# A change to a kernel

A Trainium2 kernel in raw Bass. Each change is traced through the code before it is run; then its result is given, and at the end why.

## The inputs

The reference program's inputs, by name, type and shape:

~~~text
x: float32 [16, 100, 128]
ctx_1024: float32 [16, 1444, 128]
mask_BxSxS2_ik0: int32 [16, 100, 1444]
mask_Bx1x1xS2_ik0: int32 [16, 1, 1, 1444]
L0_xattn_W: float32 [128, 128]
L0_xattn_b: float32 [128]
L0_ffn_routers: float32 [4, 128, 16]
L0_ffn_W1: float32 [16, 128, 512]
L0_ffn_W2: float32 [16, 512, 128]
L1_xattn_wq: float32 [128, 128]
L1_xattn_bq: float32 [128]
L1_xattn_wk: float32 [128, 128]
L1_xattn_bk: float32 [128]
L1_xattn_wv: float32 [128, 128]
L1_xattn_bv: float32 [128]
L1_xattn_wo: float32 [128, 128]
L1_xattn_bo: float32 [128]
L1_ffn_W_r: float32 [128, 128]
L1_ffn_W_k: float32 [128, 128]
L1_ffn_W_v: float32 [128, 128]
L1_ffn_mu_r: float32 [128]
L1_ffn_mu_k: float32 [128]
L2_xattn_wq: float32 [128, 128]
L2_xattn_bq: float32 [128]
L2_xattn_wk: float32 [128, 128]
L2_xattn_bk: float32 [128]
L2_xattn_wv: float32 [128, 128]
L2_xattn_bv: float32 [128]
L2_xattn_wo: float32 [128, 128]
L2_xattn_bo: float32 [128]
L2_ffn_router_w: float32 [128, 64]
L2_ffn_router_b: float32 [64]
L2_ffn_w1: float32 [64, 128, 32]
L2_ffn_b1: float32 [64, 32]
L2_ffn_w2: float32 [64, 32, 128]
L2_ffn_b2: float32 [64, 128]
L2_ffn_sw1: float32 [2, 128, 256]
L2_ffn_sb1: float32 [2, 256]
L2_ffn_sw2: float32 [2, 256, 128]
L2_ffn_sb2: float32 [2, 128]
L3_xattn_Wq: float32 [128, 128]
L3_xattn_bq: float32 [128]
L3_xattn_Wkv: float32 [128, 256]
L3_xattn_bkv: float32 [256]
L3_xattn_Wproj: float32 [128, 128]
L3_xattn_bproj: float32 [128]
L3_xattn_gq: float32 [8]
L3_xattn_gk: float32 [8]
L3_ffn_Wg: float32 [128, 8]
L3_ffn_W1: float32 [8, 128, 512]
L3_ffn_b1: float32 [8, 512]
L3_ffn_W2: float32 [8, 512, 128]
L3_ffn_b2: float32 [8, 128]
~~~

## The kernel

This version passes the check below. Parts that the changes do not touch are left out, as marked.

~~~python
from contextlib import ExitStack
import concourse.bass as bass
from concourse import mybir
F32 = mybir.dt.float32
F32R = mybir.dt.float32r
I32 = mybir.dt.int32
U32 = mybir.dt.uint32
ALU = mybir.AluOpType
ACT = mybir.ActivationFunctionType
X = mybir.AxisListType.X
B, SQ, D = 16, 100, 128
SK = 1444
NT = B * SQ
KT = (SK + 127) // 128
KLAST = SK - 128 * (KT - 1)
H, HD = 16, 8
GH = 4
GROUPS = H // GH
GQ = GH * SQ
TG = 4
BG = B // TG
NTG = NT // TG
# ... lines 23 to 40 left out
    def __init__(self, eng, sem, per=0):
        self.eng, self.sem, self.per, self.base, self.n = eng, sem, per, 0, 0
# ... lines 43 to 45 left out
    def done(self, ins):
        ins.then_inc(self.sem, 1)
        self.n += 1
        self.eng.wait_ge(self.sem, self.base + self.n)
class Scope:
# ... lines 51 to 61 left out
    def sb(self, name, shape, dtype=F32):
        return self.stack.enter_context(self.nc.sbuf_tensor(f"{self.tag}_{name}", shape, dtype))
# ... lines 64 to 68 left out
    def sems(self, names):
        return [self.sem(n) for n in names.split()]
# ... lines 71 to 75 left out
        block = c.block()
        @block.sync
        def _(sp):
            sp.dma_start(k.x[:, :, :], ins["x"].rearrange("b q d -> q b d")).then_inc(x_in, 16)
            sp.wait_ge(x_in, 16)
# ... lines 81 to 112 left out
        def _(dve):
            dve.wait_ge(made, 1)
            ch = Chain(dve, made)
            ch.n = 1
            ch.done(dve.tensor_reduce(k.groupmask[:, :], k.headmask[:, :].rearrange("p (g j) -> p j g", j=GH), X, ALU.add))
            ch.done(dve.tensor_reduce(k.first[:, :], k.inhead[:, :, :], X, ALU.add))
            ch.done(dve.tensor_scalar(k.negident[:, :], k.ident[0:H, 0:H], -1.0, None, ALU.mult))
# ... lines 120 to 128 left out
        block = c.block()
        if loads is not None:
            @block.sync
            def _(sp):
                loads(sp)
        @block.vector
        def _(dve):
            ch = Chain(dve, step)
            for h, s in enumerate(halves):
                ch.done(dve.tensor_reduce(total[:, s], k.x[:, s, :], X, ALU.add))
                ch.done(dve.tensor_scalar(mean[:, s], total[:, s], 1.0 / D, None, ALU.mult))
                dve.tensor_tensor(centred[:, s, :], k.x[:, s, :],
                                  mean[:, s].unsqueeze(2).to_broadcast([SQ, B // 2, D]), ALU.subtract).then_inc(centred_ready, 1)
            for h, s in enumerate(halves):
                dve.wait_ge(squared, h + 1)
                ch.done(dve.tensor_reduce(spread[:, s], square[:, s, :], X, ALU.add))
                dve.tensor_scalar(var[:, s], spread[:, s], 1.0 / D, 1e-5, ALU.mult, ALU.add).then_inc(var_ready, 1)
            for h, s in enumerate(halves):
                dve.wait_ge(std_ready, h + 1)
                ch.done(dve.reciprocal(inv[:, s], std[:, s]))
                for g in range(h * TG // 2, (h + 1) * TG // 2):
                    s = slice(g * BG, (g + 1) * BG)
                    dve.tensor_tensor(square[:, s, :], centred[:, s, :],
                                      inv[:, s].unsqueeze(2).to_broadcast([SQ, BG, D]), ALU.mult).then_inc(xn_ready, 1)
        @block.tensor
        def _(pe):
            for g in range(TG):
                pe.wait_ge(xn_ready, g + 1)
                for j in range(BG):
                    last = pe.transpose(turned[:, g, j * SQ:(j + 1) * SQ], square[:, g * BG + j, :], k.ident[0:SQ, 0:SQ])
                last.then_inc(turned_ready, 1)
        @block.scalar
        def _(act):
            act.preload_act_table(ACT.Sqrt)
            for h, s in enumerate(halves):
                act.wait_ge(centred_ready, h + 1)
                act.activation(square[:, s, :], centred[:, s, :], ACT.Square).then_inc(squared, 1)
            for h, s in enumerate(halves):
                act.wait_ge(var_ready, h + 1)
                act.activation(std[:, s], var[:, s], ACT.Sqrt).then_inc(std_ready, 1)
            for g in range(TG):
                act.wait_ge(turned_ready, g + 1)
                act.copy(k.xnT[:, g * NTG:(g + 1) * NTG], turned[:, g, 0:NTG]).then_inc(copied, 1)
def l0_attention(nc, k, m, ins):
    with Scope(nc, "l0a") as c:
        w = c.sb("w", [128, D])
        bias = c.sb("b", [128, 1])
# ... lines 176 to 180 left out
        qT = c.sb("qT", [128, B, SQ])
# ... lines 182 to 187 left out
        probs = c.sb("probs", [SQ, 2, SK])
# ... lines 189 to 193 left out
        py = c.ps("py", [128, 2, 512])
# ... lines 195 to 199 left out
        q1_ready, scored, masked, maxed, exped, turned, kept, outed, added, step = c.sems(
            "q1_ready scored masked maxed exped turned kept outed added step")
        block = c.block()
# ... lines 203 to 284 left out
        def _(act):
# ... lines 286 to 292 left out
            def turns(b, j):
                act.wait_ge(turned, b + 3)
                act.wait_ge(outed, b + 1)
                act.copy(probsT[:, j, 0:KT - 1, :],
                         ps[:, j, 0:128 * (KT - 1)].rearrange("p (t q) -> p t q", q=128)[:, :, 0:SQ]).then_inc(step, 1)
                act.copy(probsT[0:KLAST, j, KT - 1, :],
                         ps[0:KLAST, j, 128 * (KT - 1):128 * (KT - 1) + SQ]).then_inc(step, 1)
                act.wait_ge(step, 2 * b + 2)
                act.sem_inc(kept, 1)
            act.sem_inc(turned, 2)
            act.sem_inc(outed, 2)
# ... lines 304 to 313 left out
        def _(dve):
            dve.sem_inc(added, 2)
# ... lines 316 to 322 left out
            def maxes(b, h, j):
                dve.tensor_copy(q1[:, j, :], qT[:, b, :]).then_inc(q1_ready, 1)
                dve.wait_ge(mask_in[j], 16 * h + 16)
                dve.tensor_scalar(dropped[:, j, :], mask[:, j, :], -1.0, 1.0, ALU.mult, ALU.add).then_inc(masked, 1)
                dve.wait_ge(masked, b + 1)
                dve.wait_ge(scored, b + 1)
# ... lines 329 to 331 left out
                dve.tensor_reduce(negmax[:, j:j + 1], logits[:, j, :], X, ALU.max, negate=True).then_inc(maxed, 1)
            def adds(b, j):
                dve.wait_ge(exped, b + 1)
# ... lines 335 to 350 left out
PC = 2 * (HD + 1)
VC = GROUPS * PAIRS * PC
UNITS = KT * GROUPS
SPAN = 3
SLOTS = UNITS // SPAN
# ... lines 356 to 362 stand in the diff
        self.anyvalid = o.sb("anyvalid", [128, B])
def keys_values(nc, k, store, ins):
    with Scope(nc, "kv") as c:
        w = c.sb("w", [128, 3, 2, D])
        cols = c.sb("cols", [128, 4])
        eps = c.sb("eps", [128, 1])
        maskcol = c.sb("maskcol", [128, B, KT], I32)
# ... lines 370 to 376 stand in the diff
        klog = c.sb("klog", [128, 512])
        kinv = c.sb("kinv", [128, 3, 512])
        kp = c.ps("kp", [128, 3, 512])
        vp = c.ps("vp", [128, 3, 512])
        np_ = c.ps("np", [128, 2, 512])
        w_in, mask_in = c.sems("w_in mask_in")
# ... lines 383 to 390 stand in the diff
        @block.sync
        def _(sp):
            for n in (1, 2, 3):
                sp.dma_start(w[:, n - 1, 0, :], ins[f"wk{n}"]).then_inc(w_in, 16)
                sp.dma_start(w[:, n - 1, 1, :], ins[f"wv{n}"]).then_inc(w_in, 16)
                sp.dma_start(cols[:, n - 1:n], ins[f"bk{n}"]).then_inc(w_in, 16)
            sp.dma_start(cols[:, 3:4], ins["gk3"]).then_inc(w_in, 16)
            sp.dma_start(maskcol[:, :, :], ins["keymask_cols"]).then_inc(mask_in, 16)
# ... lines 399 to 406 stand in the diff
                if n == 3 and b + 2 < B:
                    sp.wait_ge(v_full, 3 * i + 3)
                    sp.dma_start(ctxT[:, b % 2, 0:SK], ins["ctxT"][b + 2]).then_inc(ctx_in[b % 2], 16)
            for j in range(2):
                sp.wait_ge(k_out[j], 16 * len(ITEMS) // 2)
            for j in range(3):
                sp.wait_ge(v_out[j], 16 * B)
        @block.tensor
        def _(pe):
            pe.wait_ge(w_in, 160)
            pe.wait_ge(tails, 2)
            pe.wait_ge(counted, 1)
            pe.matmul(np_[:, 0, 0:B], k.ones[:, :], anyrow[:, :], start=True, stop=True).then_inc(counted, 1)
# ... lines 420 to 426 stand in the diff
                pe.wait_ge(sq_made, 3 * b + ci + 1)
                if 3 * b + ci >= 2:
                    pe.wait_ge(n_logged, 3 * b + ci - 1)
                pe.matmul(np_[:, (3 * b + ci) % 2, 0:m], k.blockavg[:, :], ksq[:, ci, 0:m], start=True, stop=True).then_inc(n_full, 1)
            def value(i, b, n, ci):
                if i:
                    pe.wait_ge(v_made, 3 * i - 2 + ci)
                for t in range(4 * ci, 4 * ci + 4):
                    last = pe.matmul(vp[:, ci, (t % 4) * D:(t % 4 + 1) * D], ctxT[:, b % 2, t * 128:(t + 1) * 128],
                                     w[:, n - 1, 1, :], start=True, stop=True)
                last.then_inc(v_full, 1)
            for i, (b, n) in enumerate(ITEMS):
# ... lines 439 to 449 left out
        def _(act):
            act.preload_act_table_set("natural_log_exp_and_others")
            act.wait_ge(w_in, 160)
            def high(i, n, ci):
                a, m = KCHUNKS[ci]
# ... lines 455 to 467 stand in the diff
            def inverse(b, ci):
                a, m = KCHUNKS[ci]
                q = 3 * b + ci
                act.wait_ge(n_full, q + 1)
                if q:
                    act.wait_ge(inv_made, q)
                act.activation(klog[:, 0:m], np_[:, q % 2, 0:m], ACT.Ln, bias=eps[:, 0:1]).then_inc(n_logged, 1)
                act.wait_ge(n_logged, q + 1)
                if b:
                    act.wait_ge(normal, q - 2)
                act.activation(kinv[:, ci, 0:m], klog[:, 0:m], ACT.Exp, scale=-0.5).then_inc(inv_made, 1)
            for i, (b, n) in enumerate(ITEMS):
                for ci in range(3):
                    if n < 3:
                        high(i, n, ci)
                    else:
                        raw(i, b, ci)
                for ci in range(3):
                    if n == 1:
                        act.wait_ge(v_full, 3 * i + ci + 1)
                        if ci == 0:
                            act.wait_ge(tails, 5)
                            if b:
                                act.wait_ge(v_out[0], 16 * b)
                        act.copy(vst[:, 0, 4 * ci:4 * ci + 4, :].rearrange("p t (h e) -> p (t h) e", e=HD + 1)[:, :, 0:HD],
                                 vp[:, ci, :].rearrange("p (h e) -> p h e", e=HD)).then_inc(v_made, 1)
                    if n == 3:
                        inverse(b, ci)
        @block.vector
        def _(dve):
            ch = Chain(dve, step)
            dve.memset(ctxT[:, 0, SK:], 0.0).then_inc(tails, 1)
            dve.memset(ctxT[:, 1, SK:], 0.0).then_inc(tails, 1)
# ... lines 501 to 504 left out
            dve.sem_inc(ones_made, 2)
            dve.wait_ge(mask_in, 16)
            ch.done(dve.tensor_scalar(store.keep[:, :, :], maskcol[:, :, :], 0, None, ALU.not_equal))
            dve.tensor_reduce(anyrow[:, :], store.keep[:, :, :], X, ALU.max).then_inc(counted, 1)
            dve.wait_ge(counted, 2)
            ch.done(dve.tensor_scalar(store.anyvalid[:, :], np_[:, 0, 0:B], 1.0, None, ALU.min))
            ch.done(dve.tensor_scalar(none[:, :], store.anyvalid[:, :], -1.0, 1.0, ALU.mult, ALU.add))
            dve.tensor_tensor(store.keep[:, :, :], store.keep[:, :, :], none[:, :].unsqueeze(2).to_broadcast([128, B, KT]),
# ... lines 513 to 515 left out
            def heads(j, ci):
                return vst[:, j, 4 * ci:4 * ci + 4, :].rearrange("p t (h e) -> p (t h) e", e=HD + 1)[:, :, 0:HD]
            for i, (b, n) in enumerate(ITEMS):
# ... lines 519 to 529 stand in the diff
                            dve.wait_ge(v_out[n - 1], 16 * b)
                        from_ = vp[:, ci, :].rearrange("p (h e) -> p h e", e=HD)
                        if n == 2:
                            keep = store.keep[:, b, 4 * ci:4 * ci + 4]
                            dve.tensor_tensor(vst[:, 1, 4 * ci:4 * ci + 4, :].rearrange("p t (h e) -> p t h e", e=HD + 1)[:, :, :, 0:HD],
                                              vp[:, ci, :].rearrange("p (t h e) -> p t h e", t=4, e=HD),
                                              keep.unsqueeze(2).unsqueeze(3).to_broadcast([128, 4, H, HD]), ALU.mult).then_inc(v_made, 1)
                        else:
                            dve.tensor_copy(heads(2, ci), from_).then_inc(v_made, 1)
# ... lines 539 to 555 stand in the diff
    with Scope(nc, f"a{layer}") as c:
        wq = c.sb("wq", [128, D])
        wo = c.sb("wo", [128, D])
# ... lines 559 to 565 stand in the diff
        masks_in = c.sem("masks_in")
# ... lines 567 to 575 stand in the diff
            names = ["bq", "bv"] + (["gq"] if normed else [])
            for n, name in enumerate(names):
                sp.dma_start(cols[:, n:n + 1], ins[f"{name}{layer}"]).then_inc(cols_in, 16)
            sp.dma_start(wo[:, :], ins[f"wo{layer}"]).then_inc(w_in, 16)
            sp.dma_start(bo[:, :], ins[f"bo{layer}"].partition_broadcast(SQ)).then_inc(cols_in, 16)
            for b in range(2):
                load_keys(sp, b)
# ... lines 583 to 595 stand in the diff
        bound = c.sb("bound", [1, 2])
# ... lines 597 to 605 stand in the diff
            batchrow = c.sb("batchrow", [B, GQ])
# ... lines 607 to 636 stand in the diff
                at = 32 * g + (HD + 1) * j
                sp.dma_start(wo2[at:at + HD, p, :], ins[f"wo{layer}"][h * HD:(h + 1) * HD, :]).then_inc(wo_in, 16)
            for b in range(2, B):
# ... lines 640 to 648 stand in the diff
            for g in range(TG):
                pe.matmul(score[:, g * 512:g * 512 + NTG], wq[:, :], k.xnT[:, g * NTG:(g + 1) * NTG],
                          start=True, stop=True).then_inc(q_full, 1)
            if normed:
                for g in range(TG):
                    pe.wait_ge(q_ready, g + 1)
                    pe.matmul(score[:, g * 512:g * 512 + NTG], k.blockavg[:, :],
                              qsq[:, g * NTG:(g + 1) * NTG], start=True, stop=True).then_inc(q_full, 1)
# ... lines 657 to 662 left out
            def mix(b, t):
# ... lines 664 to 667 left out
                pe.wait_ge(exped, b * SLOTS + (4 * t + 3) // SPAN + 1)
                for p in range(PAIRS):
                    for g in range(GROUPS):
                        u = 4 * t + g
                        last = pe.matmul(numer[32 * g:32 * g + PC, p * 2 * SQ:(p + 1) * 2 * SQ],
# ... lines 673 to 675 left out
                                         start=(t == 0 and p == 0), stop=(t == KT - 1), skip_group_check=True)
                last.then_inc(mixed, 1)
            def maxima(b):
                j = b % 2
                if b:
                    pe.wait_ge(exped, b * SLOTS)
                    pe.wait_ge(added, b - 1)
                if masked:
                    pe.wait_ge(row_ready, b + 1)
                for h in range(H):
                    pe.wait_ge(max_free, b * H + h + 1)
# ... lines 687 to 694 stand in the diff
                    last.then_inc(max_full, 1)
                pe.wait_ge(max_free, b * H + H + 2)
                pe.transpose(misc[0:H, 0:SQ], rowmax[:, :], k.ident[0:SQ, 0:SQ]).then_inc(turned, 1)
                pe.wait_ge(shift_ready, b + 1)
            def scores(b, s, shifted):
                j, n = b % 2, b * SLOTS + s
                if n >= 2:
                    pe.wait_ge(exped, n - 1)
# ... lines 703 to 710 stand in the diff
                            last = pe.matmul(to, droprows[:, t * 128:(t + 1) * 128], batchrow[:, :], start=False, stop=True)
                last.then_inc(scored, 1)
# ... lines 713 to 720 stand in the diff
                        if b < B:
                            scores(b, s, shifted)
                        for t in range(KT):
                            at = (4 * t + 3) // SPAN + 2
                            if at == s and b < B:
                                mix(b, t)
                            if at == s + SLOTS and b:
# ... lines 728 to 738 left out
            pe.wait_ge(wo_in, 16 * H)
            pe.wait_ge(cleared, 2)
            pe.wait_ge(flag_ready, 1)
            pe.sem_inc(parted, 1)
# ... lines 743 to 748 left out
        def _(act):
            act.wait_ge(cols_in, COLS)
            if normed:
                steps = Chain(act, a_step)
                act.preload_act_table_set("natural_log_exp_and_others")
                act.wait_ge(q_free, 1)
# ... lines 755 to 761 stand in the diff
            for n in range(B * SLOTS):
                b, s = divmod(n, SLOTS)
                act.wait_ge(scored, n + 1)
                if n >= NP:
                    pb, ps_ = divmod(n - NP, SLOTS)
                    act.wait_ge(mixed, pb * KT + (ps_ * SPAN + SPAN - 1) // GROUPS + 1)
                act.activation(probs[:, n % NP, :].rearrange("p (g q) -> p g q", g=SPAN), slot_ps[:, n % 2, :, 0:GQ],
                               ACT.Exp, scale=HSCALE).then_inc(exped, 1)
        @block.vector
        def _(dve):
            steps = Chain(dve, d_step)
            dve.memset(wo2[:, :, :], 0.0).then_inc(cleared, 1)
            if normed:
                dve.memset(eps[:, :], 1e-6).then_inc(q_free, 1)
            dve.wait_ge(cols_in, COLS)
            for g in range(TG):
                s = slice(g * BG, (g + 1) * BG)
                dve.wait_ge(q_full, g + 1)
                steps.done(dve.tensor_scalar(qT[:, s, :], score[:, g * 512:g * 512 + NTG].rearrange("p (b q) -> p b q", q=SQ),
                                             cols[:, 0:1], None, ALU.add))
                if masked:
                    steps.done(dve.tensor_tensor(qT[:, s, :], qT[:, s, :],
                                                 store.anyvalid[:, s].unsqueeze(2).to_broadcast([128, BG, SQ]), ALU.mult))
                if normed:
                    dve.tensor_tensor(qsq[:, g * NTG:(g + 1) * NTG].rearrange("p (b q) -> p b q", q=SQ), qT[:, s, :], qT[:, s, :],
                                      ALU.mult).then_inc(q_ready, 1)
            if normed:
                for g in range(TG):
# ... lines 790 to 804 stand in the diff
            if masked:
                dve.wait_ge(masks_in, 16)
                steps.done(dve.memset(droprows[:, :], 0.0))
                steps.done(dve.tensor_scalar(droprows[:, 0:SK], maskrow[:, :], 0, None, ALU.not_equal))
                steps.done(dve.tensor_reduce(any16[:, :], droprows[:, 0:SK], X, ALU.max))
                steps.done(dve.tensor_scalar(any16[:, :], any16[:, :], -NEG, None, ALU.mult))
                steps.done(dve.tensor_scalar(droprows[:, 0:SK], droprows[:, 0:SK], -1.0, any16[:, 0:1], ALU.add, ALU.mult))
            dve.wait_ge(bound_full, 1)
            steps.done(dve.tensor_reduce(bound[:, 0:1], numer[0:1, 0:B * H], X, ALU.max))
            steps.done(dve.tensor_scalar(bound[:, 1:2], bound[:, 0:1], SAFE / HSCALE, -1.0, ALU.is_lt, ALU.mult))
            dve.memset(numer[:, :], 0.0).then_inc(numer_free, 1)
# ... lines 816 to 830 stand in the diff
                if masked:
                    dve.tensor_copy(batchrow[:, :], k.ident[0:B, b:b + 1].to_broadcast([B, GQ])).then_inc(row_ready, 1)
                for h in range(H):
                    dve.wait_ge(max_full, b * H + h + 1)
                    dve.tensor_reduce(rowmax[:, h:h + 1], score[0:SQ, (h % 2) * 1536:(h % 2) * 1536 + SK], X, ALU.max)\
                        .then_inc(max_free, 1)
                dve.wait_ge(turned, b + 1)
                dve.tensor_tensor(shift[:, :, :], misc[0:H, 0:SQ].unsqueeze(1).to_broadcast([H, H, SQ]),
                                  k.negident[:, :].unsqueeze(2).to_broadcast([H, H, SQ]), ALU.mult).then_inc(shift_ready, 1)
            def batches(shifted):
# ... lines 841 to 843 left out
                if shifted:
                    dve.sem_inc(max_free, 2)
                for b in range(B + 1):
# ... lines 847 to 850 left out
                    if b:
                        dve.wait_ge(mixed, b * KT)
# ... lines 853 to 856 left out
                        dve.sem_inc(numer_free, 1)
# ... lines 858 to 865 left out
            dve.sem_inc(parted, 1)
# ... lines 867 to 871 left out
def softmax_rows(dve, act_done, ch, logits, top, e, total, inv, probs, exp_ready, exped, E):
    wide = lambda a: a.unsqueeze(2).to_broadcast([SQ, B, E])
    ch.done(dve.tensor_reduce(top[:, :], logits[:, :, :], X, ALU.max))
    dve.tensor_tensor(e[:, :, :], logits[:, :, :], wide(top[:, :]), ALU.subtract).then_inc(exp_ready, 1)
    dve.wait_ge(exped, act_done)
# ... lines 877 to 888 left out
def l1_ffn(nc, k, ins):
    with Scope(nc, "f1") as c:
# ... lines 891 to 904 left out
        part = c.sb("part", [SQ, B, D])
        ps = c.ps("ps", [128, TG, 512])
        pv = c.ps("pv", [128, TG, 512])
        k_full, relued, squared, r_full, gated, v_full, step = c.sems(
            "k_full relued squared r_full gated v_full step")
        block = c.block()
# ... lines 911 to 952 left out
        def _(act):
            for g in range(TG):
                act.wait_ge(k_full, g + 1)
                act.activation(act_k[:, g * NTG:(g + 1) * NTG], ps[:, g, 0:NTG], ACT.Relu).then_inc(relued, 1)
            for g in range(TG):
                act.wait_ge(r_full, g + 1)
                act.activation(gate[:, g * BG:(g + 1) * BG, :], ps[0:SQ, g, :].rearrange("q (b d) -> q b d", d=D),
                               ACT.Sigmoid).then_inc(gated, 1)
def l2_ffn(nc, k, ins):
    with Scope(nc, "f2") as c:
# ... lines 963 to 979 left out
        logits, e, probs, left, chosen = (c.sb(n, [SQ, B, E2]) for n in "logits e probs left chosen".split())
# ... lines 981 to 988 left out
        py = c.ps("py", [128, 2, 512])
# ... lines 990 to 993 left out
        block = c.block()
        CH = HC2 + SC2
        @block.sync
        def _(sp):
            sp.wait_ge(cut, 3)
            for part in range(2):
                sp.dma_start(picker[part * E2:(part + 1) * E2, :, :].bitcast(F32), picked[:, :, :]).then_inc(picker_in, 16)
        @block.gpsimd
        def _(pool):
            band = picked[:, :, :].rearrange("e c (j f) -> e (c j) f", f=H2)
            pool.memset(picked[:, :, :], 1.0).then_inc(cut, 1)
            for n, sign in enumerate((-1, 1)):
                pool.wait_ge(cut, n + 1)
                pool.affine_select(out=band, in_=band, pattern=[[sign, E2], [0, H2]], base=0, channel_multiplier=-sign,
                                   compare_op=ALU.is_ge, fill=0.0).then_inc(cut, 1)
# ... lines 1009 to 1070 left out
        def _(pe):
# ... lines 1072 to 1093 left out
            def group(g):
# ... lines 1095 to 1107 left out
                for j in range(BG):
                    to = py[0:SQ, 0, j * D:(j + 1) * D]
# ... lines 1110 to 1129 left out
def all_experts(nc, k, experts, E, func, gates, acc):
    with Scope(nc, "f3d") as c:
# ... lines 1132 to 1135 left out
        py = c.ps("py", [128, 2, 512])
        h_full, h_ready, y_full, y_added, own_ready, step = c.sems(
            "h_full h_ready y_full y_added own_ready step")
        block = c.block()
        HALVES = E // 2
        @block.sync
        def _(sp):
            with sp.Fori(1, HALVES) as i:
                for j in range(2):
                    sp.wait_ge(y_full, TG * (2 * i + j) - TG + 2)
                    experts.load(sp, 2 * i + j, j)
# ... lines 1147 to 1183 left out
        def _(act):
            act.sem_inc(h_ready, FC)
            act.preload_act_table(func)
            def ups(e, i, j):
                act.wait_ge(w_in[j], W_IN * i + W_IN)
                for g in range(TG):
                    s = TG * e + g
                    act.wait_ge(y_full, s + 1)
                    for ci in range(FC):
                        act.wait_ge(h_full, FC * s + ci + 1)
                        act.activation(hidden[:, g % 2, ci, :], ph[:, ci, 0:NTG], func,
                                       bias=b1[:, j, ci:ci + 1]).then_inc(h_ready, 1)
            act.sem_inc(y_full, 2)
            with act.Fori(0, HALVES) as i:
                ups(2 * i, i, 0)
                ups(2 * i + 1, i, 1)
        @block.vector
        def _(dve):
            dve.sem_inc(y_added, 2)
            def adds(e, j):
                dve.tensor_copy(own[:, j, :], gates[:, :, e]).then_inc(own_ready, 1)
                dve.wait_ge(own_ready, e + 1)
                for g in range(TG):
                    s = TG * e + g
                    dve.wait_ge(y_full, s + 3)
                    for jb in range(BG):
                        b = g * BG + jb
                        dve.scalar_tensor_tensor(acc[:, b, :], py[0:SQ, g % 2, jb * D:(jb + 1) * D], own[:, j, b:b + 1],
                                                 acc[:, b, :], ALU.mult, ALU.add).then_inc(step, 1)
                    dve.wait_ge(step, s * BG + BG)
                    dve.sem_inc(y_added, 1)
            with dve.Fori(0, HALVES) as i:
                adds(2 * i, 0)
                adds(2 * i + 1, 1)
def l0_round(nc, k, m, ins, layer):
    rows_, router = m.rows, m.router
    with Scope(nc, f"f0r{layer}") as c:
        logits, e, probs, hit, onehot, pos = (c.sb(n, [SQ, B, E0]) for n in "logits e probs hit onehot pos".split())
        before = c.sb("before", [SQ, B + 1, E0])
# ... lines 1223 to 1238 left out
        py = c.ps("py", [128, 2, 512])
# ... lines 1240 to 1246 left out
        block = c.block()
# ... lines 1248 to 1251 left out
        def groups(eng, group):
# ... lines 1253 to 1257 left out
        def _(sp):
            sp.wait_ge(sorted_, 16 * B)
            for i in range(BLOCKS // GB):
                sp.dma_start(xs[:, i * GB:(i + 1) * GB, :],
                             m.sorted[i * GB * 128:(i + 1) * GB * 128, :].rearrange("(s p) d -> p s d", p=128))\
                    .then_inc(xs_in[i], 16)
            for i in range(BLOCKS // GB):
                sp.wait_ge(ys_ready, C + (i + 1) * GB)
                sp.dma_start(m.outputs[i * GB * 128:(i + 1) * GB * 128, :].rearrange("(s p) d -> p s d", p=128),
                             ys[:, i * GB:(i + 1) * GB, :]).then_inc(ys_out, 16)
        @block.gpsimd
        def _(pool):
            pool.wait_ge(slot_ready, 1)
            if layer == 0:
                pool.wait_ge(m.cleared, 16 * -(-BLOCKS * 128 // NT))
            for b in range(B):
                pool.indirect_dma_start(m.sorted, bass.IndirectOffsetOnAxis(slot[:, b:b + 1], 0),
                                        rows_[:, b, :], None).then_inc(sorted_, 16)
            pool.wait_ge(sorted_, 16 * B)
            pool.wait_ge(ys_out, 16 * (BLOCKS // GB))
            for b in range(B):
                pool.indirect_dma_start(rows_[:, b, :], None, m.outputs,
                                        bass.IndirectOffsetOnAxis(slot[:, b:b + 1], 0)).then_inc(fetched[b // BG], 16)
# ... lines 1281 to 1337 left out
        def _(act):
            act.preload_act_table(ACT.Exp)
            act.wait_ge(exp_ready, 1)
            act.activation(e[:, :, :], e[:, :, :], ACT.Exp).then_inc(exped, 1)
            act.preload_act_table(ACT.Silu)
            act.sem_inc(silued, C)
            def group(i, head, tail):
                for n in range(GB):
                    s = i * GB + n
                    act.wait_ge(up_full, s + 2)
                    act.wait_ge(down_full, s + 1)
                    act.activation(hidden[:, n % 2, :, :], ph[:, n % 2, :].rearrange("p (c q) -> p c q", q=128),
                                   ACT.Silu).then_inc(silued, 1)
            groups(act, group)
            for g in range(TG if more else 0):
                act.wait_ge(rows_turned, g + 1)
                act.copy(k.xnT[:, g * NTG:(g + 1) * NTG], ph[:, g % 2, 0:NTG]).then_inc(copied, 1)
        @block.vector
        def _(dve):
# ... lines 1357 to 1394 left out
            def keep(s, j):
# ... lines 1396 to 1426 left out
    for layer in range(L0):
# ... lines 1428 to 1439 left out
        self.weights_in, self.router_in, self.cleared = o.sems("weights_in router_in cleared")
def l3_ffn(nc, k, ins):
    with Scope(nc, "f3") as o:
        gates = o.sb("gates", [SQ, B, E3])
        experts = Experts(o, ins)
        with Scope(nc, "f3r") as c:
# ... lines 1446 to 1454 left out
            logits, e, probs, hit, one1, one2, rest, pos, before, keep, left = (
# ... lines 1456 to 1463 left out
            routed, exp_ready, exped, ones_ready, counted, gated, turned, turned_in, b2_full, step = c.sems(
# ... lines 1465 to 1490 left out
            def _(act):
                act.preload_act_table(ACT.Exp)
                act.wait_ge(exp_ready, 1)
                act.activation(e[:, :, :], e[:, :, :], ACT.Exp).then_inc(exped, 1)
                act.wait_ge(turned, 1)
                act.copy(gatesT[:, :].rearrange("e (g t) -> e g t", g=TG), pt[0:E3, :, 0:NTG]).then_inc(turned_in, 1)
# ... lines 1497 to 1543 left out
        block = c.block()
        @block.sync
        def _(sp):
            sp.dma_start(out.rearrange("b q d -> q b d"), k.x[:, :, :]).then_inc(stored, 16)
            sp.wait_ge(stored, 16)
class Shared:
    pass
def program(nc, ins, out):
    k = Shared()
    with Scope(nc, "k") as c:
# ... lines 1554 to 1558 left out
        k.groupmask = c.sb("groupmask", [128, GH])
# ... lines 1560 to 1572 left out
        store = KeyStore(nc, c)
# ... lines 1574 to 1634 left out
~~~

## The check

Each version is built for the chip and then run in the instruction-level simulator with its race detector on. The run must end, and the outputs must be finite and agree with the reference within bounds. A version can fail by a data race, a semaphore race, a deadlock, NaN or inf, wrong values, a read of memory that it has not written, or a refusal by the build. The simulator fills memory that was never written with NaN and refuses most reads of bytes that still belong to an earlier tile.

## Change 1, to the kernel above

~~~diff
--- before.py
+++ after.py
@@ -356,7 +356,7 @@
 NP = 6
 class KeyStore:
     def __init__(self, nc, o):
-        self.keys = {n: nc.dram_tensor(f"keys{n}", (B, 2, 128, SK), F32, kind="Internal").ap() for n in (1, 2, 3)}
+        self.keys = {n: nc.dram_tensor(f"keys{n}", (B, 128, SK), F32, kind="Internal").ap() for n in (1, 2, 3)}
         self.values = {n: nc.dram_tensor(f"values{n}", (B, 128, KT * VC), F32, kind="Internal").ap() for n in (1, 2, 3)}
         self.peak = o.sb("peak", [128, 3, B])
         self.keep = o.sb("keep", [128, B, KT])
@@ -370,7 +370,7 @@
         anyrow = c.sb("anyrow", [128, B])
         none = c.sb("none", [128, B])
         ctxT = c.sb("ctxT", [128, 2, KT * 128])
-        split = c.sb("split", [128, 2, 2, SK])
+        keys = c.sb("keys", [128, 2, SK])
         vst = c.sb("vst", [128, 3, KT, VC])
         kraw = c.sb("kraw", [128, SK])
         ksq = c.sb("ksq", [128, 3, 512])
@@ -383,8 +383,8 @@
         ctx_in = c.sems("ctx_in0 ctx_in1")
         k_out = c.sems("k_out0 k_out1")
         v_out = c.sems("v_out0 v_out1 v_out2")
-        k_full, k_high, k_split, v_full, v_made, ones_made, sq_made, raw_made, n_full, n_logged, inv_made = c.sems(
-            "k_full k_high k_split v_full v_made ones_made sq_made raw_made n_full n_logged inv_made")
+        k_full, k_made, v_full, v_made, ones_made, sq_made, raw_made, n_full, n_logged, inv_made = c.sems(
+            "k_full k_made v_full v_made ones_made sq_made raw_made n_full n_logged inv_made")
         counted, step, tails, normal, logged = c.sems("counted step tails normal logged")
         block = c.block()
         ITEMS = [(b, n) for b in range(B) for n in (1, 2, 3)]
@@ -399,8 +399,8 @@
             for b in range(2):
                 sp.dma_start(ctxT[:, b, 0:SK], ins["ctxT"][b]).then_inc(ctx_in[b], 16)
             for i, (b, n) in enumerate(ITEMS):
-                sp.wait_ge(k_split, 3 * i + 3)
-                sp.dma_start(store.keys[n][b].rearrange("h p s -> p h s"), split[:, i % 2, :, :]).then_inc(k_out[i % 2], 16)
+                sp.wait_ge(k_made, 3 * i + 3)
+                sp.dma_start(store.keys[n][b], keys[:, i % 2, :]).then_inc(k_out[i % 2], 16)
                 sp.wait_ge(v_made, 3 * i + 3)
                 sp.wait_ge(ones_made, b + 3)
                 sp.dma_start(store.values[n][b], vst[:, n - 1, :, :].rearrange("p t c -> p (t c)")).then_inc(v_out[n - 1], 16)
@@ -420,7 +420,7 @@
             def key(i, b, n, ci):
                 a, m = KCHUNKS[ci]
                 if i:
-                    pe.wait_ge(k_split, 3 * i - 2 + ci)
+                    pe.wait_ge(k_made, 3 * i - 2 + ci)
                 pe.matmul(kp[:, ci, 0:m], w[:, n - 1, 0, :], ctxT[:, b % 2, a:a + m], start=True, stop=True).then_inc(k_full, 1)
             def norm(b, ci):
                 a, m = KCHUNKS[ci]
@@ -455,13 +455,12 @@
                 act.wait_ge(k_full, 3 * i + ci + 1)
                 if ci == 0 and i >= 2:
                     act.wait_ge(k_out[i % 2], 16 * (i // 2))
-                act.activation(split[:, i % 2, 0, a:a + m].bitcast(F32R), kp[:, ci, 0:m], ACT.Identity,
-                               bias=cols[:, n - 1:n]).then_inc(k_high, 1)
+                act.activation(keys[:, i % 2, a:a + m], kp[:, ci, 0:m], ACT.Identity, bias=cols[:, n - 1:n]).then_inc(k_made, 1)
             def raw(i, b, ci):
                 a, m = KCHUNKS[ci]
                 act.wait_ge(k_full, 3 * i + ci + 1)
                 if b:
-                    act.wait_ge(k_split, 3 * i - 6)
+                    act.wait_ge(normal, 3 * b - 2 + ci)
                     act.wait_ge(n_full, 3 * b - 2 + ci)
                 act.activation(kraw[:, a:a + m], kp[:, ci, 0:m], ACT.Identity, bias=cols[:, 2:3]).then_inc(raw_made, 1)
                 act.activation(ksq[:, ci, 0:m], kp[:, ci, 0:m], ACT.Square, bias=cols[:, 2:3]).then_inc(sq_made, 1)
@@ -519,11 +518,6 @@
                 j = i % 2
                 for ci in range(3):
                     a, m = KCHUNKS[ci]
-                    high, low = split[:, j, 0, a:a + m], split[:, j, 1, a:a + m]
-                    if n < 3:
-                        dve.wait_ge(k_high, 3 * (i - b) + ci + 1)
-                        dve.scalar_tensor_tensor(low.bitcast(F32R), kp[:, ci, 0:m], cols[:, n - 1:n], high,
-                                                 ALU.add, ALU.subtract).then_inc(k_split, 1)
                     if n > 1:
                         dve.wait_ge(v_full, 3 * i + ci + 1)
                         if ci == 0 and b:
@@ -539,17 +533,18 @@
                     if n == 3:
                         q = 3 * b + ci
                         dve.wait_ge(inv_made, q + 1)
-                        dve.scalar_tensor_tensor(kraw[:, a:a + m], kraw[:, a:a + m], cols[:, 3:4], kinv[:, ci, 0:m],
+                        if ci == 0 and i >= 2:
+                            dve.wait_ge(k_out[j], 16 * (i // 2))
+                        dve.scalar_tensor_tensor(keys[:, j, a:a + m], kraw[:, a:a + m], cols[:, 3:4], kinv[:, ci, 0:m],
                                                  ALU.mult, ALU.mult).then_inc(normal, 1)
                         dve.wait_ge(normal, q + 1)
-                        if ci == 0 and i >= 2:
-                            dve.wait_ge(k_out[j], 16 * (i // 2))
-                        ch.done(dve.tensor_copy(high.bitcast(F32R), kraw[:, a:a + m]))
-                        dve.tensor_tensor(low.bitcast(F32R), kraw[:, a:a + m], high, ALU.subtract).then_inc(k_split, 1)
+                        dve.sem_inc(k_made, 1)
                 if n == 2:
                     dve.tensor_copy(vst[:, 1, :, :].rearrange("p t (h e) -> p t h e", e=HD + 1)[:, :, :, HD],
                                     store.keep[:, b, :].unsqueeze(2).to_broadcast([128, KT, H])).then_inc(ones_made, 1)
-                dve.tensor_reduce(store.peak[:, n - 1, b:b + 1], split[:, j, 0, :], X, ALU.max,
+                if n < 3:
+                    dve.wait_ge(k_made, 3 * i + 3)
+                dve.tensor_reduce(store.peak[:, n - 1, b:b + 1], keys[:, j, :], X, ALU.max,
                                   apply_absolute_value=True).then_inc(logged, 1)
 def heads_attention(nc, k, ins, layer, store):
     masked, normed = layer == 2, layer == 3
@@ -559,7 +554,7 @@
         wo2 = c.sb("wo2", [128, PAIRS, D])
         cols = c.sb("cols", [128, 4])
         bo = c.sb("bo", [SQ, D])
-        kstack = c.sb("kstack", [128, 2, GROUPS * SK + 128 - KLAST], F32R)
+        kT = c.sb("kT", [128, 2, KT * 128])
         v = c.sb("v", [128, 2, KT, VC])
         w_in, wo_in, cols_in, cleared = c.sems("w_in wo_in cols_in cleared")
         k_in, v_in = c.sems("k_in0 k_in1"), c.sems("v_in0 v_in1")
@@ -567,9 +562,7 @@
         maskrow = c.sb("maskrow", [B, SK], I32) if masked else None
         def load_keys(sp, b):
             j = b % 2
-            for part in range(4):
-                sp.dma_start(kstack[32 * part:32 * part + 32, j, 0:GROUPS * SK].rearrange("p (g s) -> p g s", g=GROUPS).bitcast(F32),
-                             store.keys[layer][b][part % 2].rearrange("(g p) s -> p g s", g=GROUPS)).then_inc(k_in[j], 16)
+            sp.dma_start(kT[:, j, 0:SK], store.keys[layer][b]).then_inc(k_in[j], 16)
             sp.dma_start(v[:, j, :, :].rearrange("p t c -> p (t c)"), store.values[layer][b]).then_inc(v_in[j], 16)
         def loads(sp):
             sp.dma_start(wq[:, :], ins[f"wq{layer}"]).then_inc(w_in, 16)
@@ -583,13 +576,12 @@
             if masked:
                 sp.dma_start(maskrow[:, :], ins["keymask"].rearrange("b o s -> (b o) s")).then_inc(masks_in, 16)
         layernorm(nc, k, f"ln{layer}", loads=loads)
-        qrep = c.sb("qrep", [128, GROUPS, B, SQ])
+        qT = c.sb("qT", [128, B, SQ])
         qmax = c.sb("qmax", [128, B])
         prod = c.sb("prod", [128, B])
         bvrep = c.sb("bvrep", [128, SQ])
-        qstack = c.sb("qstack", [128, 2, H, SQ], F32R)
+        qblock = c.sb("qblock", [128, 2, GH, SQ])
         probs = c.sb("probs", [128, NP, SPAN * GQ])
-        qparts = c.sb("qparts", [128, 2, NT])
         own = c.sb("own", [128, PAIRS, SQ])
         rden = c.sb("rden", [128, PAIRS, SQ])
         att = c.sb("att", [128, PAIRS, SQ])
@@ -597,9 +589,6 @@
         unsafe = c.sb("unsafe", [1, 1], I32)
         rowmax = c.sb("rowmax", [SQ, H])
         shift = k.xnT[0:H, :].rearrange("h (a q) -> h a q", q=SQ)
-        early = probs[:, :, :].rearrange("p n c -> p (n c)")
-        qT = early[:, 0:NT].rearrange("p (b q) -> p b q", q=SQ)
-        qsq = early[:, NT:2 * NT]
         if masked:
             droprows = c.sb("droprows", [B, KT * 128])
             any16 = c.sb("any16", [B, 1])
@@ -607,30 +596,23 @@
         if normed:
             eps = c.sb("eps", [128, 1])
             qlog = c.sb("qlog", [128, 512])
+            qinv = c.sb("qinv", [128, NT])
+            qsq = probs[:, :, :].rearrange("p n c -> p (n c)")[:, 0:NT]
         score = c.ps("score", [128, 2 * SPAN * 512])
         numer = c.ps("numer", [128, 512])
         misc = c.ps("misc", [128, 512])
         slot_ps = score[:, :].rearrange("p (s g c) -> p s g c", s=2, g=SPAN)
-        q_full, q_free, q_ready, q_split = c.sems("q_full q_free q_ready q_split")
-        rep_in = c.sems("rep_in0 rep_in1")
+        q_full, q_free, q_ready = c.sems("q_full q_free q_ready")
         bias_full, prod_ready, bound_full, flag_ready, parted = c.sems("bias_full prod_ready bound_full flag_ready parted")
-        scored, exped, mixed, qstack_ready = c.sems("scored exped mixed qstack_ready")
+        scored, exped, mixed, qblock_ready = c.sems("scored exped mixed qblock_ready")
         numer_free, own_ready, den_full, att_ready, y_full, added = c.sems(
             "numer_free own_ready den_full att_ready y_full added")
         max_full, max_free, turned, shift_ready, row_ready = c.sems("max_full max_free turned shift_ready row_ready")
         d_step, f_step, a_step, m_step = c.sems("d_step f_step a_step m_step")
         block = c.block()
         COLS = 16 * (3 + (1 if normed else 0))
-        def replicate(eng, groups, done):
-            for part, n in enumerate((0, 0, 1, 1)):
-                if part in (0, 2):
-                    eng.wait_ge(q_split, n + 1)
-                for g in groups:
-                    eng.dma_start(qrep[32 * part:32 * part + 32, g, :, :].rearrange("p b q -> p (b q)"),
-                                  qparts[32 * g:32 * g + 32, n, :]).then_inc(done, 16)
         @block.sync
         def _(sp):
-            replicate(sp, range(2, GROUPS), rep_in[1])
             sp.wait_ge(cleared, 1)
             for h in range(H):
                 g, p, j = h // GH, h % GH // 2, h % 2
@@ -640,9 +622,6 @@
                 sp.wait_ge(scored, (b - 1) * SLOTS)
                 sp.wait_ge(mixed, (b - 1) * KT)
                 load_keys(sp, b)
-        @block.gpsimd
-        def _(pool):
-            replicate(pool, range(0, 2), rep_in[0])
         @block.tensor
         def _(pe):
             pe.wait_ge(w_in, 32)
@@ -687,8 +666,8 @@
                     g = h // GH
                     for a, m in KCHUNKS:
                         at = (h % 2) * 1536 + a
-                        last = pe.matmul(score[0:SQ, at:at + m], qstack[:, j, h, :],
-                                         kstack[:, j, g * SK + a:g * SK + a + m], start=True, stop=not masked)
+                        last = pe.matmul(score[0:SQ, at:at + m], qblock[32 * g:32 * g + 32, j, h % GH, :],
+                                         kT[32 * g:32 * g + 32, j, a:a + m], start=True, stop=not masked)
                         if masked:
                             last = pe.matmul(score[0:SQ, at:at + m], batchrow[:, 0:SQ], droprows[:, a:a + m],
                                              start=False, stop=True)
@@ -703,8 +682,8 @@
                 for i in range(SPAN):
                     t, g = divmod(s * SPAN + i, GROUPS)
                     to = slot_ps[:, n % 2, i, 0:GQ]
-                    last = pe.matmul(to, kstack[:, j, g * SK + t * 128:g * SK + (t + 1) * 128],
-                                     qstack[:, j, g * GH:(g + 1) * GH, :], start=True, stop=not shifted)
+                    last = pe.matmul(to, kT[32 * g:32 * g + 32, j, t * 128:(t + 1) * 128],
+                                     qblock[32 * g:32 * g + 32, j, :, :], start=True, stop=not shifted)
                     if shifted:
                         last = pe.matmul(to, k.ones[0:H, :], shift[:, g * GH:(g + 1) * GH, :], start=False, stop=not masked)
                         if masked:
@@ -713,8 +692,8 @@
             def batches(shifted):
                 for b in range(B + 1):
                     if b < B:
-                        pe.wait_ge(k_in[b % 2], 64 * (b // 2) + 64)
-                        pe.wait_ge(qstack_ready, b + 1)
+                        pe.wait_ge(k_in[b % 2], 16 * (b // 2) + 16)
+                        pe.wait_ge(qblock_ready, b + 1)
                         if shifted:
                             maxima(b)
                     for s in range(SLOTS):
@@ -755,7 +734,7 @@
                 for g in range(TG):
                     act.wait_ge(q_full, TG + g + 1)
                     steps.done(act.activation(qlog[:, 0:NTG], score[:, g * 512:g * 512 + NTG], ACT.Ln, bias=eps[:, 0:1]))
-                    act.activation(qparts[:, 0, g * NTG:(g + 1) * NTG], qlog[:, 0:NTG], ACT.Exp, scale=-0.5).then_inc(q_free, 1)
+                    act.activation(qinv[:, g * NTG:(g + 1) * NTG], qlog[:, 0:NTG], ACT.Exp, scale=-0.5).then_inc(q_free, 1)
                     act.wait_ge(q_free, g + 2)
             else:
                 act.preload_act_table(ACT.Exp)
@@ -790,15 +769,12 @@
                     s = slice(g * BG, (g + 1) * BG)
                     dve.wait_ge(q_free, g + 2)
                     steps.done(dve.scalar_tensor_tensor(qT[:, s, :], qT[:, s, :], cols[:, 2:3],
-                                                        qparts[:, 0, g * NTG:(g + 1) * NTG].rearrange("p (b q) -> p b q", q=SQ),
+                                                        qinv[:, g * NTG:(g + 1) * NTG].rearrange("p (b q) -> p b q", q=SQ),
                                                         ALU.mult, ALU.mult))
-            dve.tensor_copy(qparts[:, 0, :].bitcast(F32R), early[:, 0:NT]).then_inc(q_split, 1)
-            dve.wait_ge(q_split, 1)
-            dve.tensor_tensor(qparts[:, 1, :].bitcast(F32R), early[:, 0:NT], qparts[:, 0, :], ALU.subtract).then_inc(q_split, 1)
             dve.tensor_copy(bvrep[:, :], cols[:, 1:2].to_broadcast([128, SQ])).then_inc(prod_ready, 1)
             steps.done(dve.tensor_reduce(qmax[:, :], qT[:, :, :], X, ALU.max, apply_absolute_value=True))
             dve.tensor_tensor(prod[:, :], qmax[:, :], store.peak[:, layer - 1, :], ALU.mult).then_inc(prod_ready, 1)
-            dve.memset(kstack[:, :, GROUPS * SK:].bitcast(F32), 0.0).then_inc(cleared, 1)
+            dve.memset(kT[:, :, SK:], 0.0).then_inc(cleared, 1)
             dve.wait_ge(bias_full, 1)
             steps.done(dve.tensor_tensor(bo[:, :], bo[:, :], misc[0:SQ, 0:D], ALU.add))
             steps.done(dve.tensor_tensor(k.x[:, :, :], k.x[:, :, :], bo[:, :].unsqueeze(1).to_broadcast([SQ, B, D]), ALU.add))
@@ -816,15 +792,11 @@
             dve.tensor_scalar(unsafe[:, :], bound[:, 1:2], 1.0, None, ALU.add).then_inc(flag_ready, 1)
             def block_queries(b):
                 j = b % 2
-                if b == 0:
-                    for n in range(2):
-                        dve.wait_ge(rep_in[n], 128)
                 if b >= 2:
                     dve.wait_ge(scored, (b - 1) * SLOTS)
-                dve.tensor_tensor(qstack[:, j, :, :].rearrange("p (g j) q -> p g j q", j=GH),
-                                  qrep[:, :, b, :].unsqueeze(2).to_broadcast([128, GROUPS, GH, SQ]),
-                                  k.groupmask[:, :].unsqueeze(1).unsqueeze(3).to_broadcast([128, GROUPS, GH, SQ]),
-                                  ALU.mult).then_inc(qstack_ready, 1)
+                dve.tensor_tensor(qblock[:, j, :, :], qT[:, b, :].unsqueeze(1).to_broadcast([128, GH, SQ]),
+                                  k.groupmask[:, :].unsqueeze(2).to_broadcast([128, GH, SQ]),
+                                  ALU.mult).then_inc(qblock_ready, 1)
             def maxima(b):
                 if b:
                     dve.wait_ge(scored, b * SLOTS)
~~~

### Trace

1. The hunks in order.
 - KeyStore: `keys{n}` goes from (B, 2, 128, SK) to (B, 128, SK).
 - keys_values: `split` [128, 2, 2, SK] becomes `keys` [128, 2, SK].
 - Semaphores: `k_high` and `k_split` go, and `k_made` comes.
 - SP: waits `k_made` 3i+3, then stores `keys[:, i % 2, :]`.
 - PE `key`: waits `k_made` 3i-2+ci.
 - ACT `high`: writes `keys` and increments `k_made`.
 - ACT `raw`: waits on `normal` instead of `k_split`.
 - DVE: the low-part subtraction for n < 3 goes. For n == 3 it writes `keys` directly and then does `sem_inc(k_made, 1)`. The peak reduce waits `k_made` 3i+3 when n < 3.
 - heads_attention: `kstack`/`qstack`/`qrep`/`qparts` become `kT`/`qblock`/`qT`/`qinv`. `qsq` becomes a view of `probs` in the normed case only. `replicate`, `rep_in`, `q_split` and the gpsimd block go. `k_in` thresholds go from 64 to 16 per load. Matmuls use 32-partition operands at 32g.

2. Shapes of the store. `store.keys[n][b]` is now [128, SK], and `keys[:, i % 2, :]` is [128, 1444]. The reader `kT[:, j, 0:SK]` is [128, 1444] too. These agree, and no other printed user of `store.keys` remains.

3. Who increments `k_made`? For n = 1 and 2, ACT does: `act.activation(keys[...]...).then_inc(k_made, 1)`. For n = 3, DVE does: `dve.sem_inc(k_made, 1)`. Each item adds 3, so the totals 3i+3 are right. Items 0 and 1 bring it to 6 from ACT, item 2 to 9 from DVE, items 3 and 4 to 15 from ACT, and the last item, i = 47, to 144. The old `k_split` was incremented by DVE alone, so its count followed one queue. The new one counts two queues.

4. Going from ACT to DVE (item 1 to item 2): is DVE's first increment after ACT's sixth? At the end of item 1 DVE executes `dve.wait_ge(k_made, 3 * i + 3)`, which is 6. Only six ACT increments can exist by then, because item 2 runs `raw`, which does not touch `k_made`, and item 3's `high` waits `k_full` 10, which follows PE's wait for `k_made` 7. That direction is ordered.

5. Going from DVE to ACT (item 2 to item 3): can ACT's `high(3, 1, 0)` increment before DVE has made all three of item 2?
 - `high(3, 1, 0)` waits `k_full` 10 and `k_out[1]` 16 (i // 2 = 1). The latter is the store of item 1 and says nothing of item 2.
 - `k_full` 10 comes from `key(3, 1, 1, 0)`, which waits `k_made` 3·3-2+0 = 7. That is DVE's first increment of item 2 only.
 - ACT's own order puts `inverse(0, 2)` before it. For b = 0 that waits `n_full` 3, `inv_made` 2 and `n_logged` 3. `if b:` skips the wait on `normal`.
 So nothing makes ACT wait for `normal` 2 or 3.

6. A run by hand. DVE finishes ci = 0 of item 2, so `k_made` = 7. PE issues key chunk 0 of item 3 and `k_full` becomes 10. ACT has issued the Exp of `inverse(0, 2)` and starts the Identity of `high(3, 1, 0)`. DVE needs `inv_made` 3 before its last `scalar_tensor_tensor`, then `wait_ge(normal, 3)`, then the `sem_inc`. The ACT increment and DVE's last increment both follow the same Exp on different engines, and no line orders them. The value 9 can thus be reached by DVE, ACT, DVE(ci = 1), with ci = 2 still being written.

7. Which waits depend on this? SP has `sp.wait_ge(k_made, 3 * i + 3)`, which is 9 for item 2, and then stores `keys[:, 0, :]`. If ACT's increment is the one that meets it, the DMA reads columns of chunk 2 while DVE writes them. SP's wait has no companion on `normal`. PE's waits of 8 and 9 for item 3 are equally ambiguous. Their purpose, freeing `kp`, depends on ACT's reads in `raw`.

8. Does a later line in the unseen PE loop (439 to 449) close it? PE would have to wait for DVE's last `normal` of item 2 and the `sem_inc` after it before key chunk 0 of item 3. Those lines are unprinted context and belong to the passing version, where `k_split` was DVE's alone and needed no such wait. The printed helpers `key`, `value` and `norm` contain none, and `value(3, ...)` waits `v_made` 7+ci, which in item 2 comes from the copy into `heads(2, ci)`. That copy comes before the normalisation of the same ci. Even `v_made` 9 leaves the last `normal` open.

9. Later trips. At item 5 (b = 1), `inverse(1, 2)` waits `normal` q-2 = 3, the whole of batch 0 only. Item 6's `high` again needs only the first DVE increment of item 5. The overlap recurs at each b up to 14. At b = 15 no item follows.

10. The removed `k_split` wait in `raw`. The new `wait_ge(normal, 3 * b - 2 + ci)` gives, for b = 1 and ci = 0, the value 1, which is the read of `kraw` chunk 0 by batch 0. For ci = 2 it gives 3. `normal` is DVE's alone, so this closes. The buffer `keys[:, j]` is guarded for DVE by `k_out[j]` 16·(i // 2), and for ACT likewise. The DVE peak reduce of item i reads slot j, which item i + 2 rewrites. The order for that rests on PE and `k_out`, and for n = 3 it depends on waits the printed part only partly shows. It does not lead the finding.

11. heads_attention operands. `qblock[32 * g:..., j, :, :]` and `kT[32 * g:..., j, t*128:...]` both start at 32g, a legal row tile. The free size is 4·100 = 400, under 512. Tail columns 1444 to 1535 of `kT` are zeroed by `dve.memset(kT[:, :, SK:], 0.0)`, and `cleared` still counts 2. `k_in` is one DMA of 16, matching `16 * (b // 2) + 16`. `qT` is written before `qmax` and `block_queries` read it. `qinv` is written by ACT before DVE's `q_free` wait. `qsq` takes 1600 of 7200 columns of `probs`.

12. The shifted branch accumulates with `k.ones[0:H, :]`, row tile 0, into the bank just written from row tile g. The Trainium skill's PSUM page says different row tiles must not write one bank at the same time. This sits much later than keys_values, and whether that branch runs depends on data.

13. Weighing. The shared `k_made` is met first, in the earliest phase of the two, and its increments from ACT and DVE are unordered on every schedule. A data race on `keys` is a possible consequence in some timings, while the ambiguity of the wait is structural. The forecast is a semaphore race on `k_made` around item 2 and item 3.

Verdict before the run: it fails with a semaphore race (chance of passing: 6 in 100).

### Result

The version failed with a semaphore race.

~~~text
SemaphoreRace: DVE (I-8561) increments semaphore 112:kv_v_made from 3 to 4 and is not ordered after PE (I-6534)'s wait for it >= 2, which can be met by Activation (I-7680) (incremented it to 2) and also by this update: on hardware the wait may pass after either.
~~~

## Trying a fix

PE's wait for `v_made` >= 2 is `value(1, ...)` at ci = 1. ACT's second copy of item 0 is meant to meet it. DVE's 3-to-4 increment is item 1, ci = 0. It waits `v_full` 4, which follows only PE's wait for 1. The deleted `k_high` wait also put DVE behind ACT's `high(1, 2, 0)`, issued after all three copies. A `k_made` wait at n == 2 restores that.

The opposite handover has the same slip: ACT's `k_made` and `v_made` increments at item 3 do not follow all of DVE's at item 2. Also, ACT's `high(4, 2, ci)` may overwrite slot 0 while DVE's peak reduce of item 2 reads it. One ACT wait for `logged` i at each n == 1 item supplies all three orders.

~~~diff
--- before.py
+++ after.py
@@ -456,4 +456,6 @@
                 if ci == 0 and i >= 2:
                     act.wait_ge(k_out[i % 2], 16 * (i // 2))
+                if n == 1 and ci == 0 and i:
+                    act.wait_ge(logged, i)
                 act.activation(keys[:, i % 2, a:a + m], kp[:, ci, 0:m], ACT.Identity, bias=cols[:, n - 1:n]).then_inc(k_made, 1)
             def raw(i, b, ci):
@@ -519,4 +521,6 @@
                 for ci in range(3):
                     a, m = KCHUNKS[ci]
+                    if n == 2:
+                        dve.wait_ge(k_made, 3 * i + ci + 1)
                     if n > 1:
                         dve.wait_ge(v_full, 3 * i + ci + 1)
~~~

DVE's `v_made` increments at n == 2 now follow ACT's three copies, and ACT's increments at n == 1 follow DVE's whole previous item. Neither wait needs later work, so no cycle appears in the printed lines. The count assumes that only the peak reduces increment `logged`; an increment in a left-out line would weaken it. The 32-row operands, and the shifted branch that mixes row tiles in one bank, are untested and could hide a second fault. Chance of passing: 74 in 100.

The patched version passed the check.

The run confirms that the patched version passes; it was not run on a chip. The `k_made` wait cures the reported fault, and one at ci = 0 would do. No run tested either wait alone. "At each n == 1 item" is false: `and i` exempts item 0. That only the peak reduces increment `logged` rests on left-out lines, and the run does not show it. Given up is the overlap of ACT's next `high` with DVE's peak reduce. ACT could instead wait `k_made` 3i at n == 1 and `logged` i-1 at n == 2.

## Why change 1 failed

The rule is the message's: a wait must not be one that either of two unordered increments can meet. An increment that the wait did not count is safe if it is ordered after the wait, or after the increments that the wait counted. Before the change DVE's `k_high` wait gave the second order. The peak reduce's wait for `k_made` 3 does not, for it precedes the copies. A chip could be harmed: PE could write the bank ACT reads, and the Trainium skill's PSUM page reports `PSUM_COLLISION` and wrong reads.

The trace in hindsight. The verdict, a semaphore race, was right, but step 13's forecast of one on `k_made` around items 2 and 3 was not what was reported. The outcome was reached by a wrong cause: steps 3 to 7 decided it on `k_made`.
Step 13 is false where it says "The shared `k_made` is met first"; the reported race is on `v_made`, at items 0 and 1.
Step 1 noted that "the low-part subtraction for n < 3 goes", and no later step listed what its `k_high` wait had ordered.
Step 8 touched `v_made` without asking about its two engines, and rested on the left-out PE loop.
Step 10 let the reuse of a `keys` slot rest on "PE and `k_out`". For item 2's peak reduce and item 4's `high` the printed lines give neither as an order.
The `k_made` fault and this slot fault look real in the printed lines, but no run reported either. The patched version closes both with its `logged` wait.
Step 12's row-tile doubt remains in the patched version, and stays open for a chip.

To carry over. When a block is removed together with its wait, list every semaphore that this wait ordered indirectly. For each counter incremented by two engines, check at every handover, in both directions, that the later engine's increments still follow either the earlier engine's increments that a wait counts or that wait itself.
